# A change to a kernel

A Trainium2 kernel in raw Bass. Each change is traced through the code before it is run; then its result is given, and at the end why.

## The inputs

From the reference program:

~~~python
kernel_name = 'mk_hybrid_d1_jaxref_r8_fc5d6f'
~~~

The reference program's inputs, by name, type and shape:

~~~text
L0_attn_a_x: float32 [1, 2048, 128]
L0_attn_a_adaptive_scale: float32 [16]
L0_attn_a_Wq: float32 [1024, 128]
L0_attn_a_bq: float32 [1024]
L0_attn_a_Wk: float32 [1024, 128]
L0_attn_a_bk: float32 [1024]
L0_attn_a_Wv: float32 [1024, 128]
L0_attn_a_bv: float32 [1024]
L0_attn_a_Wo: float32 [128, 1024]
L0_attn_a_bo: float32 [128]
L0_attn_a_gamma: float32 [128]
L0_attn_a_beta: float32 [128]
L0_attn_b_w_aq: float32 [128, 8, 128]
L0_attn_b_w_ak: float32 [128, 8, 128]
L0_attn_b_w_av: float32 [128, 8, 128]
L0_attn_b_w_ao: float32 [8, 128, 128]
L0_ffn_W1: float32 [128, 512]
L0_ffn_b1: float32 [512]
L0_ffn_W2: float32 [512, 128]
L0_ffn_b2: float32 [128]
~~~

## The kernel

This version passes the check below. Parts that the changes do not touch are left out, as marked.

~~~python
from contextlib import ExitStack
import numpy as np
import concourse.bass as bass
from concourse import mybir
F32 = mybir.dt.float32
F32R = mybir.dt.float32r
F16 = mybir.dt.float16
I32 = mybir.dt.int32
ALU = mybir.AluOpType
ACT = mybir.ActivationFunctionType
X_AXIS = mybir.AxisListType.X
P = 128
T = 2048
D = 128
TILES = T // P
BLK = 512
BLOCKS = T // BLK
BT = BLK // P
EPS = 1e-5
HA, DA = 16, 64
SCALE_A = DA ** -0.5
ITER_A = HA // 2
UNITS_A = 2 * BLOCKS
STEPS_A = TILES // 2
G_A = UNITS_A * STEPS_A
SLOTS_A = 4
LAG_A = 3
PR_SLOTS = 3
HEAD_STEPS = (0, 4)
# ... lines 30 to 36 left out
HB, DB = 8, 128
# ... lines 38 to 45 left out
SLOTS_B = 4
PR_SLOTS_B = 3
INTER = 512
CH = INTER // P
SETTLE = [("y", 0), ("y", 1), ("y", 2), ("x", 0), ("x", 1), ("y", 3), ("x", 2), ("x", 3)]
SLOTS_LN = 8
LIFT = float(np.log(2.0 ** 8))
ROW_UNIT = 2.0 ** 15
# ... lines 54 to 56 left out
G_B = 2 * sum(steps_b(q) for q in range(BLOCKS))
def ring_items_a(ul, step, first, last):
    hs, qb = divmod(ul, BLOCKS)
# ... lines 60 to 69 left out
    if not (last and hs == 1) and qb < 3 and step in HEAD_STEPS:
        part = HEAD_STEPS.index(step)
# ... lines 72 to 103 left out
def ring_items_b(ul, step, first, last):
    hs, qb = divmod(ul, BLOCKS)
    items = []
    for item in ITEMS_OF_PLAN_B[qb, step]:
# ... lines 108 to 110 left out
        if item[0] in ("turned", "output") and first and ul == 0:
            continue
        items.append(item)
    if last and ul == UNITS_B - 1 and step in SETTLED_STEPS:
        items.append(("settled", SETTLED_STEPS.index(step)))
    return items
def target_unit(ul, target):
    hs, qb = divmod(ul, BLOCKS)
    return (hs + (target < qb)) * BLOCKS + target
def count_items(items_of, units, steps_of, last=False):
    return sum(len(items_of(ul, s, False, last)) for ul in range(units) for s in range(steps_of(ul)))
RING_A = count_items(ring_items_a, UNITS_A, lambda ul: STEPS_A)
# ... lines 123 to 129 stand in the diff
def number_items_a():
    table, n = {}, LEAD_A
    for it in range(ITER_A):
        for ul in range(UNITS_A):
            for step in range(STEPS_A):
                items = ring_items_a(ul, step, it == 0, it == ITER_A - 1)
                table[(it * UNITS_A + ul) * STEPS_A + step] = [(n + i, item) for i, item in enumerate(items)]
                n += len(items)
    assert n == END_A - 2
    return table
ITEMS_A = number_items_a()
def last_values_item(head):
    if head == 0:
        return BLOCKS + 1
    return max(n for g in range((head - 1) * BLOCKS * STEPS_A, head * BLOCKS * STEPS_A)
# ... lines 145 to 151 stand in the diff
            items_at[g].append((n, item))
            if item[0] == "rows":
                rows_of[it * UNITS_B + target_unit(ul, item[1])] = n
            elif item[0] == "values":
                values_of[it * 2 + ul // BLOCKS + 1] = n
            n += 1
    return items_at, rows_of, values_of, n
# ... lines 159 to 170 left out
def build(nc, x, adaptive_scale, Wq, bq, Wk, bk, Wv, bv, Wo, bo, gamma, beta,
          w_aq, w_ak, w_av, w_ao, W1, b1, W2, b2, rope_cos, rope_sin, out):
    ctx = ExitStack()
    with ctx:
        def sb(name, shape, dt=F32):
            return ctx.enter_context(nc.sbuf_tensor(name, shape, dt))
        def pb(name, shape):
            return ctx.enter_context(nc.psum_tensor(name, shape, F32))
        def sem(name):
            return ctx.enter_context(nc.semaphore(name))
        X = sb("X", [P, TILES, D])
        XN = sb("XN", [P, TILES, D])
        XNT = sb("XNT", [P, T])
        VP = sb("VP", [P, 2, TILES, VCOL], F16)
        PAB = sb("PAB", [P, TILES * VB])
        PBUF = sb("PBUF", [P, 3 * 2 * BLK])
# ... lines 187 to 192 stand in the diff
        b_up = sb("b_up", [P, 3 * HB])
        b_down = sb("b_down", [P, 3 * HB])
        exp_scale_b = sb("exp_scale_b", [P, HB])
        lifts_b = sb("lifts_b", [P, HB])
        RAW = sb("RAW", [P, 4 * HA * DA])
        PR = sb("PR", [P, 2, 2 * BLK])
        VF = sb("VF", [P, 2, BLK])
        F = sb("F", [P, 2, BLK])
        HS = sb("HS", [P, BLOCKS, BLK], F16)
        LS = sb("LS", [P, BLOCKS, BLK], F16)
# ... lines 203 to 214 left out
        AT = sb("AT", [P, BLK])
        AB = sb("AB", [P, BT, DB])
        SHARED = sb("SHARED", [P, max(HA * WCOL + HA + 8 * D + T, 2 * T + HB * D)])
# ... lines 218 to 221 left out
        bo_b = sb("bo_b", [P, D])
        gamma_b = sb("gamma_b", [P, D])
        beta_b = sb("beta_b", [P, D])
        b2_b = sb("b2_b", [P, D])
        b1c = sb("b1c", [P, CH])
        eps = sb("eps", [P, 1])
        stats = sb("stats", [P, BT, 6])
# ... lines 229 to 234 stand in the diff
        rden = sb("rden", [P, BT])
        ones_f = sb("ones_f", [P, P])
        bv_col = sb("bv_col", [P, HA // 2])
        vsum = sb("vsum", [P, 1])
# ... lines 239 to 242 left out
        KH16, KL16, QH16, QL16 = ([sb(f"{name}16_{i}", [P, T], F16) for i in range(2)]
# ... lines 244 to 256 left out
        QKB = SHARED[:, HA * WCOL:HA * WCOL + HA]
# ... lines 258 to 260 left out
        XH, XL = XNT[:, 0:T // 2].bitcast(F16), XNT[:, T // 2:T].bitcast(F16)
        COS = SHARED[:, 0:T]
        SIN = SHARED[:, T:2 * T]
        WAO = SHARED[:, 2 * T:2 * T + HB * D].rearrange("p (h c) -> p h c", c=D)
        WQKB = RAW[:, 0:HB * 2 * DB].rearrange("p (h a c) -> p h a c", a=2, c=DB)
        WVB = RAW[:, HB * 2 * DB:HB * 3 * DB].rearrange("p (h c) -> p h c", c=DB)
        half_ab = SLOTS_A * BLK
        PA = PAB[:, 0:half_ab].bitcast(F16).rearrange("p (s q) -> p s q", s=SLOTS_A)
        PB = PAB[:, half_ab:2 * half_ab].bitcast(F16).rearrange("p (s q) -> p s q", s=SLOTS_A)
        VBS = PAB[:, :].bitcast(F16).rearrange("p (a t c) -> p a t c", a=2, c=VB)
        w_scaled = PAB[:, half_ab:2 * half_ab].rearrange("p (h c) -> p h c", c=P)
        bv_wide = PAB[:, 0:8 * P].rearrange("p (j c) -> p j c", c=P)
        PRA = [PR[:, 0, :], PR[:, 1, :], VF[:, :, :].rearrange("p a q -> p (a q)")]
        PRB = [PR[:, 0, 0:BLK], PR[:, 0, BLK:2 * BLK], PBUF[:, 4 * BLK:5 * BLK]]
# ... lines 275 to 280 stand in the diff
        mask_raw = F[:, 0, 0:2 * P].rearrange("p (a c) -> p a c", a=2)
        ST = [pb(f"ST{i}", [P, 2 * BLK]) for i in range(2)]
        RING = [pb(f"RING{i}", [P, BLK]) for i in range(2)]
        OO = pb("OO", [P, 2 * BLK])
        O = [OO[:, 0:BLK], OO[:, BLK:2 * BLK]]
        RING3 = [RING[0], RING[1], O[1]]
        QUARTER = [ST[i // 2][:, (i % 2) * BLK:(i % 2 + 1) * BLK] for i in range(4)]
        SB = [QUARTER[0], QUARTER[1]]
        OB = [(O[0], QUARTER[2]), (O[1], QUARTER[2])]
        TURN_B = [O[0], QUARTER[0], QUARTER[1], O[0]]
        RING3B = [RING[0], RING[1], QUARTER[3]]
# ... lines 292 to 301 left out
        wb_high = sem("wb_high")
        wb_low = sem("wb_low")
        p_low_ready_b = sem("p_low_ready_b")
        vb_high = sem("vb_high")
        const_r = sem("const_r")
        chain = sem("chain")
        pchain = sem("pchain")
# ... lines 309 to 314 stand in the diff
        xnt_put = sem("xnt_put")
        xnt_ready = sem("xnt_ready")
        wt_put = sem("wt_put")
# ... lines 318 to 339 left out
        bweights = sem("bweights")
        hid_put = sem("hid_put")
        hid_ready = sem("hid_ready")
        ffn_put = sem("ffn_put")
# ... lines 344 to 347 left out
        def phase(n):
            s = Phase()
            s.ring_put = sem(f"ring_put_{n}")
            s.ring_taken = sem(f"ring_taken_{n}")
            s.rope_summed = sem(f"rope_summed_{n}")
            s.high_ready = sem(f"high_ready_{n}")
            s.operands_ready = sem(f"operands_ready_{n}")
# ... lines 355 to 361 left out
        sa, sbb = phase("a"), phase("b")
        def wait(eng, s, value):
            if not isinstance(value, int) or value > 0:
                eng.wait_ge(s, value)
        def move_queries(eng, hs, blk):
            q = slice(blk * BLK, (blk + 1) * BLK)
            high, low = HS[:, blk, :], LS[:, blk, :]
            for dst, src in ((QL16[hs][0:DA, q], high[0:DA, :]), (QL16[hs][DA:P, q], low[0:DA, :]),
                             (QH16[hs][DA:P, q], high[0:DA, :])):
                eng.dma_start(dst, src).then_inc(parts_moved[blk], 16)
        def move_keys(eng, hs, blk):
            q = slice(blk * BLK, (blk + 1) * BLK)
            high, low = HS[:, blk, :], LS[:, blk, :]
# ... lines 375 to 423 left out
        def _(pool):
            tick = [0]
            def link(ins):
                tick[0] += 1
                ins.then_inc(pchain, 1)
                pool.wait_ge(pchain, tick[0])
# ... lines 430 to 443 left out
            for i in range(2):
                pool.memset(QH16[i][0:DA, :], 0.0)
                link(pool.memset(KL16[i][0:DA, :], 0.0))
                ins = pool.memset(KL16[i][0:BT, :], ROW_UNIT)
            ins.then_inc(consts, 1)
            pool.memset(VP[:, :, :, 0:V1_AT], 1.0).then_inc(ones_set, 1)
            for i in range(4):
                pool.wait_ge(wh_ready, i + 1)
                pool.tensor_tensor(WL[:, i * 4:i * 4 + 4, 0:P], w_scaled[:, i * 4:i * 4 + 4, :],
                                   WH[:, i * 4:i * 4 + 4, 0:P], ALU.subtract).then_inc(wl_ready, 1)
# ... lines 454 to 456 left out
            pool.tensor_tensor(bv_wide, bv_col[:, :].unsqueeze(2).broadcast_to((P, 8, P)),
                               vup[:, 0:1].unsqueeze(2).broadcast_to((P, 8, P)), ALU.mult).then_inc(bv_ready, 1)
            def p_low(step, g):
                pool.wait_ge(sa.exps, g + 1)
                wait(pool, sa.pv, g - SLOTS_A + 1)
# ... lines 462 to 466 left out
            pool.tensor_tensor(XN[:, :, :], XN[:, :, :], bo_b[:, :].unsqueeze(1).broadcast_to((P, TILES, D)),
                               ALU.add).then_inc(xbo, 1)
            pool.tensor_tensor(X[:, :, :], X[:, :, :], beta_b[:, :].unsqueeze(1).broadcast_to((P, TILES, D)),
                               ALU.add).then_inc(xbo, 1)
# ... lines 471 to 473 left out
            def scale_weights_b(head):
# ... lines 475 to 479 left out
                pool.tensor_tensor(wb_tmp[:, head % 2, 2 * DB:3 * DB], WVB[:, head, :],
                                   b_up[:, at:at + 1].broadcast_to((P, DB)), ALU.mult).then_inc(wb_put, 1)
            def low_weights_b(head):
                pool.wait_ge(wb_high, head + 1)
                pool.tensor_tensor(WLB[:, head, :], wb_tmp[:, head % 2, :], WHB[:, head, :], ALU.subtract
                                   ).then_inc(wb_low, 1)
            for head in range(2):
                scale_weights_b(head)
            for b in range(BLOCKS):
                if b == 3:
                    for head in range(2):
                        low_weights_b(head)
                pool.wait_ge(y_applied, b + 1)
# ... lines 493 to 513 stand in the diff
                c0 = max(0, step - BT * (ul % BLOCKS)) * P
                pool.wait_ge(sbb.exps, g + 1)
                wait(pool, sbb.pv, g - SLOTS_B + 1)
                pool.tensor_tensor(PAL[:, g % SLOTS_B, c0:BLK], PRB[g % PR_SLOTS_B][:, c0:BLK],
                                   PAH[:, g % SLOTS_B, c0:BLK], ALU.subtract).then_inc(p_low_ready_b, 1)
                prepared = it * 2 + ul // BLOCKS + 2
                if prepared < HB and (ul % BLOCKS, step) == (2, 7):
                    scale_weights_b(prepared)
# ... lines 522 to 530 stand in the diff
                act.wait_ge(var_ready, n + 1)
                slot = n % SLOTS_LN
                act.activation(std[:, slot, :], meanvar[:, slot, :, 1], ACT.Sqrt, bias=eps[:, :]
                               ).then_inc(std_ready, 1)
            def transposed_block(n, bank):
                act.wait_ge(xnt_put, n + 1)
                b = n % BLOCKS
                act.activation(XNT[:, b * BLK:(b + 1) * BLK], bank, ACT.Copy).then_inc(xnt_ready, 1)
# ... lines 539 to 542 left out
            for half in range(2):
                act.activation(PAB[:, half * 8 * P:(half + 1) * 8 * P].rearrange("p (h c) -> p h c", c=P),
                               wqk_raw[:, half * 8:half * 8 + 8, :], ACT.Square, scale=16.0).then_inc(squared, 1)
# ... lines 546 to 548 left out
            def high_block(n, bank):
                act.wait_ge(xnt_put, n + 1)
                q = slice(n % BLOCKS * BLK, (n % BLOCKS + 1) * BLK)
                act.activation(XH[:, q], bank[:, :], ACT.Copy).then_inc(xh_ready, 1)
# ... lines 553 to 558 left out
            for b in range(2):
                high_block(2 + b, O[b])
                act.wait_ge(sa.ring_taken, b + 1)
                move_keys(act, 0, b)
            act.wait_ge(vscale_ready, 2)
            for i in range(2):
                act.wait_ge(wt_put, 4 + i + 1)
                act.activation(WH[:, i * 8:(i + 1) * 8, WV_AT:WCOL], QUARTER[i].rearrange("p (a c) -> p a c", c=DA),
                               ACT.Copy, scale=vup[:, 0:1]).then_inc(wv_high, 1)
            for b in range(2, BLOCKS):
                act.wait_ge(sa.ring_taken, b + 1)
                move_keys(act, 0, b)
            for i in range(2):
                act.wait_ge(wt_put, 6 + i + 1)
                act.activation(WoT[:, i * 4:i * 4 + 4, :], QUARTER[2 + i].rearrange("p (a c) -> p a c", c=P),
                               ACT.Copy, scale=vdown[:, 0:1]).then_inc(wt_act, 1)
            for g in range(ITER_A * G_A):
                u, step = divmod(g, STEPS_A)
                wait(act, p_low_ready, g - PR_SLOTS + 1)
                act.wait_ge(sa.scores, g + 1)
                head = u // BLOCKS
                scale = exp_scale[:, head:head + 1]
                act.activation(PRA[g % PR_SLOTS], ST[step % 2][:, :], ACT.Exp, scale=scale)
                wait(act, sa.pv, g - SLOTS_A + 1)
                act.activation(PA[:, step % SLOTS_A, :], ST[step % 2][:, :], ACT.Exp, scale=scale
                               ).then_inc(sa.exps, 1)
                if u == 1 and step in (1, 3, 5):
                    act.wait_ge(bweights, 48)
# ... lines 587 to 645 stand in the diff
                c0 = max(0, step - BT * qb) * P
                scale = exp_scale_b[:, head:head + 1]
                wait(act, p_low_ready_b, g - PR_SLOTS_B + 1)
                act.wait_ge(sbb.scores, g + 1)
                act.activation(PRB[g % PR_SLOTS_B][:, c0:BLK], SB[g % 2][:, c0:BLK], ACT.Exp, scale=scale)
                wait(act, sbb.pv, g - SLOTS_B + 1)
                act.activation(PAH[:, g % SLOTS_B, c0:BLK], SB[g % 2][:, c0:BLK], ACT.Exp, scale=scale
                               ).then_inc(sbb.exps, 1)
                for n, item in ITEMS_B[g]:
                    if item[0] == "values":
                        values_high_b(1 - hs, item[1], RING3B[n % 3], n)
                if head + 2 < HB and (qb, step) == (2, 10):
                    high_weights_b(head + 2)
                if g == len(PLACES_B) - TILES + 3:
# ... lines 660 to 666 stand in the diff
            deviations(4 * BLOCKS + 2)
            relus(1, 0)
            deviations(4 * BLOCKS + 3)
            relus(1, 1)
            for b in range(2, BLOCKS):
                last_block(b)
                relus(1, b)
        @block.vector
        def _(dve):
            tick = [0]
            def link(ins):
                ins.then_inc(chain, 1)
                tick[0] += 1
                dve.wait_ge(chain, tick[0])
            def statistics(n, b, src):
                for i in range(BT):
                    ins = dve.bn_stats(stats[:, i, :], src[:, b * BT + i, :])
                link(ins)
                for i in range(BT):
                    ins = dve.bn_aggr(meanvar[:, n % SLOTS_LN, i, :], stats[:, i, :])
                ins.then_inc(var_ready, 1)
            def normalise(n, b, src=X, signal=xn_ready):
                slot = n % SLOTS_LN
                dve.wait_ge(std_ready, n + 1)
                dve.reciprocal(rstd[:, slot, :], std[:, slot, :]).then_inc(rstd_ready, 1)
                dve.wait_ge(rstd_ready, n + 1)
                for i in range(BT):
                    ins = dve.tensor_scalar(XN[:, b * BT + i, :], src[:, b * BT + i, :], meanvar[:, slot, i, 0:1],
                                            rstd[:, slot, i:i + 1], ALU.subtract, ALU.mult)
                ins.then_inc(signal, 1)
# ... lines 697 to 752 left out
            def low_block(count, b, bank):
                dve.wait_ge(xh_ready, count)
                q = slice(b * BLK, (b + 1) * BLK)
                dve.tensor_tensor(XL[:, q], bank[:, :], XH[:, q], ALU.subtract).then_inc(xnt_ready, 1)
# ... lines 757 to 764 left out
            def take_projected_a(head, blk, bank, item):
                dve.wait_ge(sa.ring_put, item + 1)
                wait(dve, parts_moved[blk], head * MOVES * 16)
                bias = QKB[:, head:head + 1]
# ... lines 769 to 800 left out
            def take_turned(s, bank, item):
                dve.wait_ge(s.ring_put, item + 1)
                dve.tensor_copy(AT[:, :], bank[:, :]).then_inc(s.ring_taken, 1)
# ... lines 804 to 808 left out
            def sum_squares_b(i):
                dve.wait_ge(b_squared, i + 1)
                src = PBUF[:, i * 8 * DB:(i + 1) * 8 * DB].rearrange("p (h c) -> p h c", c=DB)
# ... lines 812 to 840 left out
            def normalise_a(ul, units_done):
                hs, qb = divmod(ul, BLOCKS)
                dve.wait_ge(sa.pv, units_done * STEPS_A)
                o = O[0][:, 0:BT * V2_AT].rearrange("p (q c) -> p q c", c=V2_AT)
                link(dve.reciprocal(rden[:, :], o[:, :, 0]))
                dve.tensor_tensor(A2[:, qb * BT:(qb + 1) * BT, hs * DA:(hs + 1) * DA], o[:, :, V1_AT:V2_AT],
                                  rden[:, :].unsqueeze(2).broadcast_to((P, BT, DA)), ALU.mult
                                  ).then_inc(a2_ready, 1)
# ... lines 849 to 865 left out
            dve.tensor_tensor(bo_b[:, :], bo_b[:, :], QUARTER[2][:, 0:D], ALU.add).then_inc(bo_ready, 1)
# ... lines 867 to 875 left out
            for g in range(ITER_A * G_A):
# ... lines 877 to 882 left out
                for n, item in ITEMS_A[g]:
# ... lines 884 to 897 left out
                    else:
                        take_output(sa, bank, n, XN, (qb - 1) % BLOCKS)
            def settle(*places):
                for i in places:
                    what, b = SETTLE[i]
                    if what == "x":
                        a = X[:, b * BT:(b + 1) * BT, :]
                        dve.wait_ge(y_ready, b + 1)
                        link(dve.tensor_tensor(a, a, XN[:, b * BT:(b + 1) * BT, :], ALU.add))
                    else:
# ... lines 908 to 936 stand in the diff
                wait(dve, sbb.operands_ready, index - 1)
                s, r = j % 2, bank
                q = slice(j // 2 * BLK, (j // 2 + 1) * BLK)
                half = DB // 2
                dve.tensor_tensor(F[:, s, :], r[:, :], COS[:, q], ALU.mult)
                dve.tensor_tensor(SWAP[0:half, s, :], r[half:P, :], SIN[0:half, q], ALU.mult)
                dve.tensor_tensor(SWAP[half:P, s, :], r[0:half, :], SIN[half:P, q], ALU.mult
                                  ).then_inc(sbb.ring_taken, 1)
            def normalise_b(ul, steps_done):
# ... lines 946 to 949 left out
                link(dve.reciprocal(rden[:, 3:4], fourth[:, 0:1]))
                dve.tensor_scalar(AB[:, 3, :], fourth[:, V1B_AT:V2B_AT], rden[:, 3:4], None, ALU.mult
                                  ).then_inc(sbb.fourth_taken, 1)
                dve.tensor_tensor(AB[:, 0:3, :], o[:, :, V1B_AT:V2B_AT],
                                  rden[:, 0:3].unsqueeze(2).broadcast_to((P, 3, DB)), ALU.mult
                                  ).then_inc(sbb.o_taken, 1)
            def take_values_b(hs, part, bank, item, count):
                dve.wait_ge(vb_high, count)
# ... lines 958 to 986 stand in the diff
                n = ROWS_LEAD_B + 1 + i
                take_max(sbb, RING3B[n % 3], n, qt, c, BLK if c < 1 else (qt + 1) * P, 2, i == 2 * BT - 1, 0)
            take_rows(sbb, RING3B[(LEAD_B - 1) % 3], LEAD_B - 1, MROW[0:BT, 1, :])
            def last_ln(b):
                dve.wait_ge(var_ready, 4 * BLOCKS + b)
                statistics(4 * BLOCKS + b, b, X)
            def take_settled(b, bank, item):
                dve.wait_ge(sbb.ring_put, item + 1)
                dve.tensor_copy(XNT[:, b * BLK:(b + 1) * BLK], bank[:, :]).then_inc(sbb.ring_taken, 1)
            for g, (it, ul, step) in enumerate(PLACES_B):
# ... lines 997 to 999 left out
                if place == 1:
                    dve.wait_ge(sbb.ring_taken, output_of_last_head_b(1) + 1)
# ... lines 1002 to 1028 left out
            dve.wait_ge(sbb.ring_taken, n)
# ... lines 1030 to 1034 left out
            dve.wait_ge(sbb.ring_taken, n + 2)
# ... lines 1036 to 1040 left out
        def _(pe):
            def turn_block(n, b, bank):
                for i in range(BT):
                    ins = pe.transpose(bank[:, i * P:(i + 1) * P], XN[:, b * BT + i, :], ident[:, :])
# ... lines 1045 to 1048 left out
            for i in range(8):
# ... lines 1050 to 1065 left out
                src = (wqk_raw, wqk_raw, wqk_raw, wqk_raw, wv_raw, wv_raw, wo_raw, wo_raw)[i]
                at = (i if i < 4 else i % 2) * 4
                for j in range(4):
                    ins = pe.transpose(bank[:, j * P:(j + 1) * P], src[:, at + j, :], ident[:, :])
                ins.then_inc(wt_put, 1)
            def claim(s, item):
                wait(pe, s.ring_taken, item - 2)
# ... lines 1073 to 1082 left out
            def values_a(half, item, head):
# ... lines 1084 to 1086 left out
                for t in range(8):
# ... lines 1088 to 1091 left out
                    ins = pe.matmul(bank, XL[:, m], wh, start=False, stop=True)
# ... lines 1093 to 1116 left out
            def turned(s, bank, item, src, units_done):
# ... lines 1118 to 1120 left out
                for i in range(BT):
                    ins = pe.transpose(bank[:, i * P:(i + 1) * P], src[:, i, :], ident[:, :])
                ins.then_inc(s.ring_put, 1)
            def output(s, bank, item, w, turned_item):
                claim(s, item)
                pe.wait_ge(s.ring_taken, turned_item + 1)
                for i in range(BT):
                    ins = pe.matmul(bank[:, i * D:(i + 1) * D], AT[:, i * P:(i + 1) * P], w, start=True, stop=True)
# ... lines 1129 to 1142 left out
            for j in range(8):
                ins = pe.matmul(QUARTER[2][:, 0:D], bv_wide[:, j, :], WoT[:, j, :], start=(j == 0), stop=(j == 7))
# ... lines 1145 to 1152 left out
            def pv_a(g, j):
# ... lines 1154 to 1160 left out
                for qt in range(BT):
                    at = j * BLK + qt * P
                    high, low = PA[:, step % SLOTS_A, at:at + P], PB[:, step % SLOTS_A, at:at + P]
# ... lines 1164 to 1167 left out
                    ins = pe.matmul(o, low, v[:, 0:V2_AT], start=False, stop=(m == TILES - 1),
# ... lines 1169 to 1171 left out
            def output_a(item, turned_item, pair):
                claim_a(item)
                pe.wait_ge(sa.ring_taken, turned_item + 1)
                for i in range(BT):
                    ins = pe.matmul(RING3[item % 3][:, i * D:(i + 1) * D], AT[:, i * P:(i + 1) * P], WoT[:, pair, :],
                                    start=True, stop=True)
                ins.then_inc(sa.ring_put, 1)
            def turned_a(item, qb, units_done):
                claim_a(item)
                pe.wait_ge(a2_ready, units_done)
                for i in range(BT):
                    ins = pe.transpose(RING3[item % 3][:, i * P:(i + 1) * P], A2[:, qb * BT + i, :], ident[:, :])
# ... lines 1184 to 1204 left out
            for g in range(ITER_A * G_A):
# ... lines 1206 to 1212 left out
                for j in range(2):
# ... lines 1214 to 1216 left out
                    ins = pe.matmul(tile, KL16[hs][:, keys], QH16[hs][:, q], start=False, stop=True)
# ... lines 1218 to 1241 left out
            def hidden_part(r, b, j):
                wait(pe, hid_ready, (r * BLOCKS + b - 1) * CH + j + 1)
                pe.matmul(QUARTER[j], W1s[:, j * P:(j + 1) * P], XNT[:, b * BLK:(b + 1) * BLK], start=True,
                          stop=True).then_inc(hid_put, 1)
            def hidden(r, b):
                pe.wait_ge(xnt_ready, BLOCKS + b + 1 if r == 0 else 3 * BLOCKS + b - 1)
                for j in range(CH):
                    hidden_part(r, b, j)
            def turn_x(n):
                pe.wait_ge(xn_ready, n + 1)
                wait(pe, xnt_ready, n)
                turn_block(n, n % BLOCKS, O[0])
            def ffn_out(r, b):
                wait(pe, x_ready, r * BLOCKS + b)
                pe.wait_ge(hid_ready, (r * BLOCKS + b + 1) * CH)
                for i in range(BT):
                    for j in range(CH):
                        ins = pe.matmul(O[1][:, i * D:(i + 1) * D], HID[b % 2][:, j, i * P:(i + 1) * P],
                                        W2s[:, j, :], start=(j == 0), stop=(j == CH - 1))
                ins.then_inc(ffn_put, 1)
# ... lines 1262 to 1272 left out
            def project_b(j, bank, item, head):
                claim(sbb, item)
                pe.wait_ge(wb_low, head + 1)
                q = slice(j // 2 * BLK, (j // 2 + 1) * BLK)
                w = slice(j % 2 * DB, (j % 2 + 1) * DB)
                pe.matmul(bank[:, :], WHB[:, head, w], XH[:, q], start=True, stop=False)
                pe.matmul(bank[:, :], WLB[:, head, w], XH[:, q], start=False, stop=False)
                pe.matmul(bank[:, :], WHB[:, head, w], XL[:, q], start=False, stop=True).then_inc(sbb.ring_put, 1)
            def values_b(part, bank, item, head):
                claim(sbb, item)
                pe.wait_ge(wb_low, head + 1)
                wh, wl = WHB[:, head, 2 * DB:3 * DB], WLB[:, head, 2 * DB:3 * DB]
                for t in range(BT):
                    m = slice((part * BT + t) * P, (part * BT + t + 1) * P)
                    v = bank[:, t * DB:(t + 1) * DB]
                    pe.matmul(v, XH[:, m], wh, start=True, stop=False)
                    pe.matmul(v, XH[:, m], wl, start=False, stop=False)
                    ins = pe.matmul(v, XL[:, m], wh, start=False, stop=True)
                ins.then_inc(sbb.ring_put, 1)
            def max_b(hs, qb, i, c, bank, item, head):
                if (i, c) == (0, 0):
                    pe.wait_ge(sbb.operands_ready, head * 2 * BLOCKS + 2 * (qb + 1))
                claim(sbb, item)
                width = BLK if c < qb else (i + 1) * P
                at = qb * BLK + i * P
                if c == qb:
                    pe.matmul(bank[:, i * P:(i + 1) * P], mask_ident[:, :], later_keys[:, :], start=True, stop=True)
                pe.matmul(bank[:, 0:width], QH16[hs][:, at:at + P], KH16[hs][:, c * BLK:c * BLK + width],
                          start=(c < qb), stop=True, skip_group_check=True).then_inc(sbb.ring_put, 1)
# ... lines 1302 to 1324 stand in the diff
            def scores_b(g):
                it, ul, step = PLACES_B[g]
                hs, qb = divmod(ul, BLOCKS)
                if step == 0:
                    pe.wait_ge(sbb.ring_taken, ROWS_OF_B[it * UNITS_B + ul] + 1)
                wait(pe, sbb.exps, g - 1)
                keys = slice(step * P, (step + 1) * P)
# ... lines 1332 to 1343 left out
            def pv_b(g, half):
                it, ul, step = PLACES_B[g]
                hs, qb = divmod(ul, BLOCKS)
                if half == 0:
                    if step == 0:
                        pe.wait_ge(sbb.ring_taken, VALUES_OF_B[it * 2 + hs] + 1)
                        wait(pe, sbb.o_taken, it * UNITS_B + ul - 1)
                    pe.wait_ge(p_low_ready_b, g + 1)
                v = VBS[:, hs, step, :]
                for qt in range(max(2 * half, step - BT * qb), 2 * half + 2):
                    if step == 0 and qt == 3:
                        wait(pe, sbb.fourth_taken, it * UNITS_B + ul)
# ... lines 1356 to 1358 left out
                    high, low = PAH[:, g % SLOTS_B, tile], PAL[:, g % SLOTS_B, tile]
# ... lines 1360 to 1363 left out
                    ins = pe.matmul(o, low, v[:, 0:V2B_AT], start=False, stop=(step == BT * qb + qt),
                                    skip_group_check=True)
                if half == 1:
                    ins.then_inc(sbb.pv, 1)
            def settled_b(item, b):
                claim(sbb, item)
                pe.wait_ge(xn_ready, 3 * BLOCKS + b + 1)
                for i in range(BT):
                    ins = pe.transpose(RING3B[item % 3][:, i * P:(i + 1) * P], XN[:, b * BT + i, :], ident[:, :])
                ins.then_inc(sbb.ring_put, 1)
# ... lines 1374 to 1441 left out
def rope_tables():
    half = DB // 2
# ... lines 1444 to 1465 left out
~~~

## The check

Each version is built for the chip and then run in the instruction-level simulator with its race detector on. The run must end, and the outputs must be finite and agree with the reference within bounds. A version can fail by a data race, a semaphore race, a deadlock, NaN or inf, wrong values, a read of memory that it has not written, or a refusal by the build. The simulator fills memory that was never written with NaN and refuses most reads of bytes that still belong to an earlier tile.

## Change 1, to the kernel above

~~~diff
--- before.py
+++ after.py
@@ -123,7 +123,9 @@
 RING_A_LAST = count_items(ring_items_a, UNITS_A, lambda ul: STEPS_A, last=True)
 LEAD_A = BLOCKS + 2 + 16 + 1 + 4
 ROWS_LEAD = BLOCKS + 2 + 16
-ROWS_LEAD_B = 3 * BLOCKS + BT
+PROJECT_AT = (0, 4, 9, 14)
+VALUES_AT = (8, 13, 18, 19)
+ROWS_LEAD_B = 5 * BLOCKS + BT
 LEAD_B = ROWS_LEAD_B + 1 + 2 * BT + 1
 SKIP = 2
 END_A = LEAD_A - SKIP + 1 + (ITER_A - 1) * RING_A + RING_A_LAST + 2
@@ -145,7 +147,7 @@
                for n, item in ITEMS_A[g] if item[0] == "values")
 PLACES_B = [(it, ul, step) for it in range(ITER_B) for ul in range(UNITS_B) for step in range(steps_b(ul % BLOCKS))]
 def number_items_b():
-    items_at, rows_of, values_of, n = {}, {0: ROWS_LEAD_B, 1: LEAD_B - 1}, {0: 3 * BLOCKS - 1}, LEAD_B
+    items_at, rows_of, values_of, n = {}, {0: ROWS_LEAD_B, 1: LEAD_B - 1}, {0: VALUES_AT[BLOCKS - 1]}, LEAD_B
     for g, (it, ul, step) in enumerate(PLACES_B):
         items_at[g] = []
         for item in ring_items_b(ul, step, it == 0, it == ITER_B - 1):
@@ -187,6 +189,7 @@
         WHB = sb("WHB", [P, HB, 3 * DB], F16)
         WLB = sb("WLB", [P, HB, 3 * DB], F16)
         wb_tmp = sb("wb_tmp", [P, 2, 3 * DB])
+        swapped_b = sb("swapped_b", [P, 2, 2, DB], F16)
         b_sums = sb("b_sums", [P, 3 * HB])
         b_bound = sb("b_bound", [P, 3 * HB])
         b_exp = sb("b_exp", [P, 3 * HB])
@@ -229,6 +232,7 @@
         meanvar = sb("meanvar", [P, SLOTS_LN, BT, 2])
         std = sb("std", [P, SLOTS_LN, BT])
         rstd = sb("rstd", [P, SLOTS_LN, BT])
+        shift = sb("shift", [P, SLOTS_LN, BT])
         maxes = sb("maxes", [P, BT, BLOCKS])
         negmax = sb("negmax", [P, BT])
         negparts = sb("negparts", [P, BT])
@@ -275,6 +279,9 @@
         PAH = PBUF[:, 0:2 * BLK].bitcast(F16).rearrange("p (s q) -> p s q", s=SLOTS_B)
         PAL = PBUF[:, 2 * BLK:4 * BLK].bitcast(F16).rearrange("p (s q) -> p s q", s=SLOTS_B)
         SWAP = PR[:, 1, :].rearrange("p (s q) -> p s q", s=2)
+        HSF = HS[:, :, :].rearrange("p a q -> p (a q)").bitcast(F32).rearrange("p (s q) -> p s q", s=2)
+        F_LEAD = [F[:, 0, :], F[:, 1, :], VF[:, 0, :], VF[:, 1, :]]
+        SWAP_LEAD = [SWAP[:, 0, :], SWAP[:, 1, :], HSF[:, 0, :], HSF[:, 1, :]]
         HID = [VP[:, :, :, :].rearrange("p a t c -> p (a t c)")[:, 0:2 * CH * BLK].bitcast(F32),
                PAB[:, 0:CH * BLK]]
         HID = [h.rearrange("p (j q) -> p j q", j=CH) for h in HID]
@@ -309,6 +316,9 @@
         var_ready = sem("var_ready")
         std_ready = sem("std_ready")
         rstd_ready = sem("rstd_ready")
+        shift_ready = sem("shift_ready")
+        swapped_ready = sem("swapped_ready")
+        xb2 = sem("xb2")
         y_applied = sem("y_applied")
         y_ready = sem("y_ready")
         xn_ready = sem("xn_ready")
@@ -493,21 +503,32 @@
                 y = XN[:, b * BT:(b + 1) * BT, :]
                 pool.tensor_tensor(y, y, gamma_b[:, :].unsqueeze(1).broadcast_to((P, BT, D)), ALU.mult
                                    ).then_inc(y_ready, 1)
-            def rope_sum_b(j, item):
+            def add_b2(r, b):
+                pool.wait_ge(xn_ready, (1 + 2 * r) * BLOCKS + b + 1)
+                a = X[:, b * BT:(b + 1) * BT, :]
+                pool.tensor_tensor(a, a, b2_b[:, :].unsqueeze(1).broadcast_to((P, BT, D)), ALU.add).then_inc(xb2, 1)
+            half = DB // 2
+            for part, src in enumerate((WHB, WLB)):
+                two = src[:, 0, 0:2 * DB].rearrange("p (a c) -> p a c", c=DB)
+                pool.tensor_copy(swapped_b[:, part, :, 0:half], two[:, :, half:DB])
+                pool.tensor_copy(swapped_b[:, part, :, half:DB], two[:, :, 0:half]).then_inc(swapped_ready, 1)
+            for b in range(BLOCKS):
+                add_b2(0, b)
+            def rope_sum_b(j, item, f, swap):
                 pool.wait_ge(sbb.ring_taken, item + 1)
-                s = j % 2
-                pool.tensor_tensor(F[:, s, :], F[:, s, :], SWAP[:, s, :], ALU.add).then_inc(sbb.rope_summed, 1)
-            def low_b(hs, j, index):
+                pool.tensor_tensor(f, f, swap, ALU.add).then_inc(sbb.rope_summed, 1)
+            def low_b(hs, j, index, f):
                 q = slice(j // 2 * BLK, (j // 2 + 1) * BLK)
                 high, low = ((QH16, QL16), (KH16, KL16))[j % 2]
                 pool.wait_ge(sbb.high_ready, index + 1)
-                pool.tensor_tensor(low[hs][:, q], F[:, j % 2, :], high[hs][:, q], ALU.subtract
+                pool.tensor_tensor(low[hs][:, q], f, high[hs][:, q], ALU.subtract
                                    ).then_inc(sbb.operands_ready, 1)
             for b in range(BLOCKS):
+                for i in range(2):
+                    j = 2 * b + i
+                    rope_sum_b(j, PROJECT_AT[b] + 2 * i + 1, F_LEAD[j % 4], SWAP_LEAD[j % 4])
                 for j in (2 * b, 2 * b + 1):
-                    rope_sum_b(j, j)
-                for j in (2 * b, 2 * b + 1):
-                    low_b(0, j, j)
+                    low_b(0, j, j, F_LEAD[j % 4])
             pool.wait_ge(x_ready, BLOCKS)
             pool.memset(VBS[:, :, :, 0:V1B_AT], 1.0).then_inc(ones_set, 1)
             for g, (it, ul, step) in enumerate(PLACES_B):
@@ -522,9 +543,11 @@
                 if prepared < HB and (ul % BLOCKS, step) == (3, 0):
                     low_weights_b(prepared)
                 for head, n, j in projects_before(g, 1):
-                    rope_sum_b(j, n)
+                    rope_sum_b(j, n, F[:, j % 2, :], SWAP[:, j % 2, :])
                 for head, n, j in projects_before(g, 4):
-                    low_b((head + 1) % 2, j, (head + 1) * 2 * BLOCKS + j)
+                    low_b((head + 1) % 2, j, (head + 1) * 2 * BLOCKS + j, F[:, j % 2, :])
+            for b in range(BLOCKS):
+                add_b2(1, b)
         @block.scalar
         def _(act):
             def deviations(n):
@@ -587,59 +610,96 @@
                     part = slice(step // 2 * 8 * DB, (step // 2 + 1) * 8 * DB)
                     act.activation(PBUF[:, part], RAW[:, part], ACT.Square, scale=float(np.sqrt(D))
                                    ).then_inc(b_squared, 1)
+            def relu(r, b, j):
+                n = (r * BLOCKS + b) * CH + j
+                act.wait_ge(hid_put, n + 1)
+                wait(act, ffn_put, r * BLOCKS + b - 1)
+                act.activation(HID[b % 2][:, j, :], QUARTER[j], ACT.Relu, bias=b1c[:, j:j + 1]
+                               ).then_inc(hid_ready, 1)
             def relus(r, b):
                 for j in range(CH):
-                    n = (r * BLOCKS + b) * CH + j
-                    act.wait_ge(hid_put, n + 1)
-                    wait(act, ffn_put, r * BLOCKS + b - 1)
-                    act.activation(HID[b % 2][:, j, :], QUARTER[j], ACT.Relu, bias=b1c[:, j:j + 1]
-                                   ).then_inc(hid_ready, 1)
+                    relu(r, b, j)
             def high_weights_b(head):
                 act.wait_ge(wb_put, head + 1)
                 act.activation(WHB[:, head, :], wb_tmp[:, head % 2, :], ACT.Copy).then_inc(wb_high, 1)
-            for i in range(3):
-                deviations(BLOCKS + i)
+            def normalise(n, b, src, signal):
+                slot = n % SLOTS_LN
+                act.wait_ge(shift_ready, n - BLOCKS + 1)
+                for i in range(BT):
+                    ins = act.activation(XN[:, b * BT + i, :], src[:, b * BT + i, :], ACT.Identity,
+                                         bias=shift[:, slot, i:i + 1], scale=rstd[:, slot, i:i + 1])
+                ins.then_inc(signal, 1)
+            def normalise_settled(i):
+                what, b = SETTLE[i]
+                normalise(BLOCKS + i, b, *((XN, y_applied) if what == "y" else (X, xn_ready)))
+            deviations(BLOCKS)
+            deviations(BLOCKS + 1)
+            normalise_settled(0)
+            deviations(BLOCKS + 2)
+            normalise_settled(1)
+            normalise_settled(2)
             for head in range(2):
                 high_weights_b(head)
-            for i in range(3, 5):
-                deviations(BLOCKS + i)
+            deviations(BLOCKS + 3)
+            deviations(BLOCKS + 4)
+            normalise_settled(3)
+            deviations(BLOCKS + 5)
+            normalise_settled(4)
             transposed_block(BLOCKS, O[0][:, :])
-            for i in range(5, 7):
-                deviations(BLOCKS + i)
+            deviations(BLOCKS + 6)
+            normalise_settled(5)
+            normalise_settled(6)
             transposed_block(BLOCKS + 1, O[0][:, :])
-            deviations(BLOCKS + 7)
             act.wait_ge(fw_in, 48)
             relus(0, 0)
+            deviations(BLOCKS + 7)
             transposed_block(BLOCKS + 2, O[0][:, :])
+            normalise_settled(7)
             relus(0, 1)
             transposed_block(BLOCKS + 3, O[0][:, :])
             relus(0, 2)
             deviations(3 * BLOCKS)
-            relus(0, 3)
+            relu(0, 3, 0)
+            normalise(3 * BLOCKS, 0, X, xn_ready)
+            for j in range(1, CH):
+                relu(0, 3, j)
             deviations(3 * BLOCKS + 1)
-            def high_part_b(hs, j, index, scores_before):
+            def high_part_b(hs, j, index, scores_before, f):
                 act.wait_ge(sbb.rope_summed, index + 1)
                 wait(act, sbb.scores, scores_before)
                 q = slice(j // 2 * BLK, (j // 2 + 1) * BLK)
                 high = (QH16, KH16)[j % 2]
-                act.activation(high[hs][:, q], F[:, j % 2, :], ACT.Copy).then_inc(sbb.high_ready, 1)
-            high_block(2 * BLOCKS, TURN_B[0])
-            deviations(3 * BLOCKS + 2)
-            high_block(2 * BLOCKS + 1, TURN_B[1])
-            high_block(2 * BLOCKS + 2, TURN_B[2])
-            for j in range(2):
-                high_part_b(0, j, j, 0)
-            deviations(3 * BLOCKS + 3)
-            high_block(2 * BLOCKS + 3, TURN_B[3])
-            for j in range(2, 2 * BLOCKS):
-                high_part_b(0, j, j, 0)
+                act.activation(high[hs][:, q], f, ACT.Copy).then_inc(sbb.high_ready, 1)
             def values_high_b(hs, part, bank, item):
                 act.wait_ge(sbb.ring_put, item + 1)
                 act.activation(VBS[:, hs, part * BT:(part + 1) * BT, V1B_AT:V2B_AT],
                                bank[:, :].rearrange("p (t c) -> p t c", c=DB), ACT.Copy).then_inc(vb_high, 1)
-            for part in range(BLOCKS):
-                n = 2 * BLOCKS + part
+            def lead_part(j):
+                high_part_b(0, j, j, 0, F_LEAD[j % 4])
+            def lead_values(part):
+                n = VALUES_AT[part]
                 values_high_b(0, part, RING3B[n % 3], n)
+            high_block(2 * BLOCKS, TURN_B[0])
+            normalise(3 * BLOCKS + 1, 1, X, xn_ready)
+            deviations(3 * BLOCKS + 2)
+            normalise(3 * BLOCKS + 2, 2, X, xn_ready)
+            high_block(2 * BLOCKS + 1, TURN_B[1])
+            lead_part(0)
+            lead_part(1)
+            deviations(3 * BLOCKS + 3)
+            high_block(2 * BLOCKS + 2, TURN_B[2])
+            normalise(3 * BLOCKS + 3, 3, X, xn_ready)
+            lead_part(2)
+            lead_values(0)
+            lead_part(3)
+            high_block(2 * BLOCKS + 3, TURN_B[3])
+            lead_part(4)
+            lead_values(1)
+            lead_part(5)
+            lead_part(6)
+            lead_values(2)
+            lead_values(3)
+            lead_part(7)
             for g, (it, ul, step) in enumerate(PLACES_B):
                 hs, qb = divmod(ul, BLOCKS)
                 head = it * 2 + hs
@@ -660,7 +720,8 @@
                     for b in range(2):
                         deviations(4 * BLOCKS + b)
                 for phead, n, j in projects_before(g, 3):
-                    high_part_b((phead + 1) % 2, j, (phead + 1) * 2 * BLOCKS + j, phead * (G_B // 2))
+                    high_part_b((phead + 1) % 2, j, (phead + 1) * 2 * BLOCKS + j, phead * (G_B // 2),
+                                F[:, j % 2, :])
             def last_block(b):
                 act.wait_ge(xnt_put, 3 * BLOCKS + b - 1)
                 act.activation(XNT[:, b * BLK:(b + 1) * BLK], O[0][:, :], ACT.Copy).then_inc(xnt_ready, 1)
@@ -908,29 +969,36 @@
                         dve.wait_ge(sa.ring_taken, END_A if b == 3 else END_A - 2)
                     dve.wait_ge(var_ready, BLOCKS + i)
                     statistics(BLOCKS + i, b, X if what == "x" else XN)
-            def normalise_settled(i):
-                what, b = SETTLE[i]
-                normalise(BLOCKS + i, b, *((XN, y_applied) if what == "y" else (X, xn_ready)))
-            settle(0, 1, 2)
-            for i in range(3):
-                normalise_settled(i)
+            def scale_and_shift(n):
+                slot = n % SLOTS_LN
+                dve.wait_ge(std_ready, n + 1)
+                dve.reciprocal(rstd[:, slot, :], std[:, slot, :]).then_inc(rstd_ready, 1)
+                dve.wait_ge(rstd_ready, n + 1)
+                dve.scalar_tensor_tensor(shift[:, slot, :], meanvar[:, slot, :, 0], -1.0, rstd[:, slot, :],
+                                         ALU.mult, ALU.mult).then_inc(shift_ready, 1)
+            settle(0, 1)
+            scale_and_shift(BLOCKS)
+            settle(2)
+            scale_and_shift(BLOCKS + 1)
+            scale_and_shift(BLOCKS + 2)
+            normalise_a(UNITS_A - 1, ITER_A * UNITS_A)
             settle(3)
-            normalise_a(UNITS_A - 1, ITER_A * UNITS_A)
-            normalise_settled(3)
+            take_turned(sa, RING3[(END_A - 2) % 3], END_A - 2)
             settle(4)
-            take_turned(sa, RING3[(END_A - 2) % 3], END_A - 2)
-            normalise_settled(4)
+            scale_and_shift(BLOCKS + 3)
             take_output(sa, RING3[(END_A - 1) % 3], END_A - 1, XN, BLOCKS - 1)
-            settle(5, 6)
-            normalise_settled(5)
-            normalise_settled(6)
+            settle(5)
+            scale_and_shift(BLOCKS + 4)
+            settle(6)
+            scale_and_shift(BLOCKS + 5)
+            scale_and_shift(BLOCKS + 6)
             settle(7)
-            normalise_settled(7)
+            scale_and_shift(BLOCKS + 7)
             def take_ffn(r, b):
+                dve.wait_ge(xb2, r * BLOCKS + b + 1)
                 dve.wait_ge(ffn_put, r * BLOCKS + b + 1)
                 a = X[:, b * BT:(b + 1) * BT, :]
-                link(dve.tensor_tensor(a, a, O[1][:, :].rearrange("p (a c) -> p a c", c=D), ALU.add))
-                dve.tensor_tensor(a, a, b2_b[:, :].unsqueeze(1).broadcast_to((P, BT, D)), ALU.add
+                dve.tensor_tensor(a, a, O[1][:, :].rearrange("p (a c) -> p a c", c=D), ALU.add
                                   ).then_inc(x_ready, 1)
             def take_projected_b(j, bank, item, index):
                 dve.wait_ge(sbb.ring_put, item + 1)
@@ -958,29 +1026,45 @@
                 v = VBS[:, hs, part * BT:(part + 1) * BT, :]
                 dve.tensor_tensor(v[:, :, V2B_AT:VB], bank[:, :].rearrange("p (t c) -> p t c", c=DB),
                                   v[:, :, V1B_AT:V2B_AT], ALU.subtract).then_inc(sbb.ring_taken, 1)
-            for b in range(BLOCKS):
+            def settle_ffn(b):
                 take_ffn(0, b)
                 dve.wait_ge(x_ready, b + 1)
                 dve.wait_ge(var_ready, 3 * BLOCKS + b)
                 statistics(3 * BLOCKS + b, b, X)
-                if b == 2:
-                    dve.wait_ge(bweights, 16 * 6)
-                if b >= 2:
-                    low_block(BLOCKS + b - 1, b - 2, TURN_B[b - 2])
-                    for j in (2 * b - 4, 2 * b - 3):
-                        take_projected_b(j, RING3B[j % 3], j, j)
-                if b != 1:
-                    for i in ((0,), (), (1, 2), (3,))[b]:
-                        normalise(3 * BLOCKS + i, i)
-            for b in range(2, BLOCKS):
-                low_block(BLOCKS + b + 1, b, TURN_B[b])
-                for j in (2 * b, 2 * b + 1):
-                    take_projected_b(j, RING3B[j % 3], j, j)
-            for part in range(BLOCKS):
-                n = 2 * BLOCKS + part
+                scale_and_shift(3 * BLOCKS + b)
+            def take_block_b(b):
+                for i in range(2):
+                    j, item = 2 * b + i, PROJECT_AT[b] + 2 * i
+                    q = slice(b * BLK, (b + 1) * BLK)
+                    dve.wait_ge(sbb.ring_put, item + 1)
+                    wait(dve, sbb.operands_ready, j - 3)
+                    dve.tensor_tensor(F_LEAD[j % 4], RING3B[item % 3][:, :], COS[:, q], ALU.mult
+                                      ).then_inc(sbb.ring_taken, 1)
+                    dve.wait_ge(sbb.ring_put, item + 2)
+                    dve.tensor_tensor(SWAP_LEAD[j % 4], RING3B[(item + 1) % 3][:, :], SIN[:, q], ALU.mult
+                                      ).then_inc(sbb.ring_taken, 1)
+            def take_lead_values(part):
+                n = VALUES_AT[part]
                 take_values_b(0, part, RING3B[n % 3], n, part + 1)
+            settle_ffn(0)
+            settle_ffn(1)
+            low_block(BLOCKS + 1, 0, TURN_B[0])
+            settle_ffn(2)
+            dve.wait_ge(bweights, 16 * 6)
+            take_block_b(0)
+            low_block(BLOCKS + 2, 1, TURN_B[1])
+            settle_ffn(3)
+            low_block(BLOCKS + 3, 2, TURN_B[2])
+            take_block_b(1)
+            take_lead_values(0)
+            low_block(BLOCKS + 4, 3, TURN_B[3])
+            take_block_b(2)
+            take_lead_values(1)
+            take_block_b(3)
+            take_lead_values(2)
+            take_lead_values(3)
             for i in range(BT):
-                n = 3 * BLOCKS + i
+                n = 5 * BLOCKS + i
                 take_max(sbb, RING3B[n % 3], n, i, 0, (i + 1) * P, 1, i == BT - 1, 0)
             take_rows(sbb, RING3B[ROWS_LEAD_B % 3], ROWS_LEAD_B, MROW[0:BT, 0, :])
             for i, (qt, c) in enumerate(max_items_b(1)):
@@ -1302,23 +1386,39 @@
             def turn_x_b(b):
                 pe.wait_ge(xn_ready, 2 * BLOCKS + b + 1)
                 turn_block(2 * BLOCKS + b, b, TURN_B[b])
+            def project_lead(b):
+                pe.wait_ge(xnt_ready, 2 * BLOCKS + b + 1)
+                q = slice(b * BLK, (b + 1) * BLK)
+                for i in range(2):
+                    item = PROJECT_AT[b] + 2 * i
+                    project_b(2 * b + i, RING3B[item % 3], item, 0)
+                    claim(sbb, item + 1)
+                    bank = RING3B[(item + 1) % 3]
+                    high, low = swapped_b[:, 0, i, :], swapped_b[:, 1, i, :]
+                    pe.matmul(bank[:, :], high, XH[:, q], start=True, stop=False)
+                    pe.matmul(bank[:, :], low, XH[:, q], start=False, stop=False)
+                    pe.matmul(bank[:, :], high, XL[:, q], start=False, stop=True).then_inc(sbb.ring_put, 1)
+            def values_lead(part):
+                n = VALUES_AT[part]
+                values_b(part, RING3B[n % 3], n, 0)
             turn_x(8)
             ffn_out(0, 2)
-            for b in range(BLOCKS):
-                pe.wait_ge(xnt_ready, 2 * BLOCKS + b + 1)
-                for j in (2 * b, 2 * b + 1):
-                    project_b(j, RING3B[j % 3], j, 0)
-                if b == 0:
-                    ffn_out(0, 3)
-                    turn_x_b(1)
-                    turn_x_b(2)
-                if b == 1:
-                    turn_x_b(3)
-            for part in range(BLOCKS):
-                n = 2 * BLOCKS + part
-                values_b(part, RING3B[n % 3], n, 0)
+            pe.wait_ge(hid_ready, BLOCKS * CH)
+            pe.wait_ge(swapped_ready, 2)
+            project_lead(0)
+            turn_x_b(1)
+            ffn_out(0, 3)
+            turn_x_b(2)
+            project_lead(1)
+            values_lead(0)
+            turn_x_b(3)
+            project_lead(2)
+            values_lead(1)
+            project_lead(3)
+            values_lead(2)
+            values_lead(3)
             for i in range(BT):
-                n = 3 * BLOCKS + i
+                n = 5 * BLOCKS + i
                 max_b(0, 0, i, 0, RING3B[n % 3], n, 0)
             rows(sbb, RING3B[ROWS_LEAD_B % 3], ROWS_LEAD_B, 0)
             pe.wait_ge(ones_set, 2)
~~~

### Trace

1. Hunks in order.
- Constants: `PROJECT_AT`, `VALUES_AT`, `ROWS_LEAD_B` 16→24, so `LEAD_B` 26→34. `number_items_b` seeds `values_of` with 19.
- New `swapped_b` (1024 B per partition) and `shift` (128 B).
- Views: `HSF` on HS, `F_LEAD` on F and VF, `SWAP_LEAD` on SWAP and HSF.
- Semaphores `shift_ready`, `swapped_ready`, `xb2`.
- Pool: `add_b2`, swap copies, `rope_sum_b`/`low_b` taking views.
- ACT: `relu`, `normalise` on ACT, new lead order.
- DVE: `scale_and_shift`, `take_ffn` with one add, `take_block_b`, new lead order.
- PE: `project_lead`, `values_lead`, new lead order.

2. Ring numbering. PE issues project 0 (items 0-3), project 1 (4-7), values 0 (8), project 2 (9-12), values 1 (13), project 3 (14-17), values 18 and 19. DVE takes in that same order. Twenty items equal 5*BLOCKS, then four maxes 20-23, rows 24, eight maxes 25-32, rows 33 = `LEAD_B - 1`. `claim` waits for item-2, so item 3 waits for 1, the release of RING[0]. Numbers agree. The bank phase in the main loop moves by 8 mod 3 = 2; the tail where QUARTER[3] returns to `hidden_part` is partly left out and cannot be judged.

3. First use of QUARTER[3] (item 2). Does relu(0,3,3) still read it? `pe.wait_ge(hid_ready, BLOCKS * CH)` is 16, all relus of round 0. Closed. `turn_x_b(1)` and `(2)` into QUARTER[0] and [1] come after the same wait. `turn_x_b(3)` reuses O[0] after `project_lead(0)` waited xnt_ready 9, the low_block of block 0.

4. Lead buffers. HS holds 4*512 fp16 = 1024 fp32, so `HSF` is two times 512. j=4 rewrites F_LEAD[0] after operands_ready 1, which is `low_b(0)`, the last reader; j=7 waits 4. SWAP_LEAD is read by `rope_sum_b` before that. VF was PRA[2]; its readers precede the sa.pv total that DVE waits for in `normalise_a`. In the main loop index 8 waits 7 while F[:,0] was last used by j=4 (needs 5). Holds.

5. Rotation arithmetic. `swapped_b[..., 0:half]` takes columns half:DB, so out partitions 0:half hold the old upper half, multiplied by SIN[0:half]; this is the old SWAP product. The three matmuls accumulate one full bank, first with start=True. Values agree.

6. Normalisation. shift = mean * -1 * rstd; ACT gives rstd*x + shift. shift_ready counts from n=4: n=12 waits 9, the ninth `scale_and_shift`. `rstd_ready` is waited by DVE itself before rstd is read. The slot of n=12 (4) was last read by ACT normalise(4), which precedes the relus that `take_ffn` depends on through ffn_put. The activation takes [P,1] bias and scale, which the Trainium skill allows on ScalarE.

7. Does the ACT/DVE interleaving deadlock? x0 needs y_ready 1: normalise(4) after deviations 4 and 5, both from settle(0,1). settle(6) needs y_ready 3, from normalise(6). ss11 needs deviations(11) after relus(0,0), fed by transposed_block(4). ss12 needs deviations(12) after relus(0,2), which needs ffn_put 1 only. turn_x(8) needs normalise(12), after relu(0,3,0). high_block(9) needs turn_x_b(1), after project_lead(0), whose items DVE takes after settle_ffn(2), whose deviations(14) precede high_block(9). settle_ffn(3) needs deviations(15), after lead_part(1), fed by items 0-3. values 18 and 19 precede lead_part(7) without depending on it. No cycle in the printed lines; 1262-1272 on PE are left out.

8. b2. add_b2(0,b) waits xn_ready 5+b, ACT's read of X block b; DVE waits xb2 before adding O[1]. Round 1 waits 13+b, the count that `settled_b` uses for the last norm. Ordered.

9. `swapped_b` inputs. Question: is each source complete when Pool copies it? Part 0 reads `WHB[:, 0, 0:2 * DB]`, written by ACT; Pool itself waited `wb_high` in `low_weights_b`. Part 1 reads `WLB[:, 0, 0:2 * DB]`, written by Pool in `low_weights_b(0)` with `.then_inc(wb_low, 1)`. Who waits for wb_low? In the printed lines only PE, in `project_b` and `values_b`. Between the write and the copy Pool runs `low_weights_b(1)`, `wait_ge(y_applied, 4)`, the block-3 gamma multiply, and the part 0 copies. y_applied 4 comes from ACT normalise(9), fed by DVE's statistics and by the gather of wh weights before it; nothing on that path waits for wb_low. low_weights_b(1) waits wb_high 2, which ACT raises from wb_put, again not wb_low.

10. Does Pool's queue order close step 9? The queue is issued in order, but issue is not completion. The Trainium skill warns that a GpSimd instruction's completion gates only what waits on its semaphore and does not hold back the next Pool instruction. Its stated stale case is data from another core's partitions; here each core reads its own 16 partitions, so stale bytes on silicon are unlikely. The check, however, asks for an ordering. The surrounding code treats same-engine hazards as needing one: `link(pool.memset(KL16[i][0:DA, :], 0.0))` puts a Pool self-wait before the overlapping memset of the same partitions, DVE waits its own x_ready before `statistics`, and `rstd_ready` is a self-wait. The new WLB read is the one dependent Pool access in the printed diff with neither a self-wait nor a trip through another engine.

11. Other Pool pairs by comparison: `low_b` after `rope_sum_b` goes through ACT's high_ready; `low_weights_b` after `scale_weights_b` goes through wb_put and wb_high; `add_b2` after the beta add goes through DVE and xn_ready. PE reads `swapped_b` after swapped_ready 2. These are closed, which isolates step 9.

12. PAB reuse. VBS part 0 overlaps HID[1], read by ffn_out(0,3); PE issues that before values_lead(0), whose ring_put ACT waits for. Closed.

13. Weighing. The lead order, ring counts and arithmetic hold. The one open place is the Pool read-after-write on WLB[:, 0], unordered on every schedule, since no wait that covers that write stands before the copy. Values would probably be right, so a report by the race detector is the likely form. The remaining doubt is whether same-core Pool order satisfies that detector. Forecast: a data race on WLB at the swap copies.

Verdict before the run: it fails with a data race (chance of passing: 32 in 100).

### Result

The version failed with a data race.

~~~text
RaceCondition: Single-core race (core 0)
READ(WLB) without proper synchronization with prior op WRITE(WLB) which is Pool instruction #549, but this READ is only synchronized with Pool instructions through #548.
Prior Instruction I-2174 :  PL TensorTensor wait:S[wb_high]>=1 out=[dt.float16@WLB_set:[[3072, 128], [1, 384]]] in=[dt.float32@wb_tmp_set:[[768, 128], [1, 384]], dt.float16@WHB_set:[[3072, 128], [1, 384]]] op=AluOpType.subtract  update:S[wb_low]++1
Current Instruction I-2181 :  PL TensorCopy out=[dt.float16@swapped_b_set+256:[[512, 128], [128, 2], [1, 64]]] in=[dt.float16@WLB_set+64:[[3072, 128], [128, 2], [1, 64]]] 
~~~

## Trying a fix

Step 9 of the trace found this fault: I-2174 is `low_weights_b(0)`, Pool instruction #549, and I-2181 is the first part-1 copy, from `WLB`, synchronized only through #548. Pool must wait on `wb_low` before copying; the count 2 covers both preceding low-weight writes.

~~~diff
--- before.py
+++ after.py
@@ -509,4 +509,5 @@
                 pool.tensor_tensor(a, a, b2_b[:, :].unsqueeze(1).broadcast_to((P, BT, D)), ALU.add).then_inc(xb2, 1)
             half = DB // 2
+            pool.wait_ge(wb_low, 2)
             for part, src in enumerate((WHB, WLB)):
                 two = src[:, 0, 0:2 * DB].rearrange("p (a c) -> p a c", c=DB)
~~~

Both `wb_low` increments are issued by Pool before the new wait, so it must end, and it orders the WLB writes before the copies. Later increments come after it in Pool's order, so no semaphore race is added and no space is used. The remaining risk is a second fault in the reordered lead or the changed ring phase, where some lines are left out. Chance of passing: 77 in 100.

The patched version passed the check.

The run confirms that a Pool wait on `wb_low` ahead of the copies cures the fault; the patched version was not run on a chip. Count 2 orders more than needed: the copies read head 0 only, so 1 would do. "Pool must wait on `wb_low`" is too strong: a `pchain` wait that covers the write would also order it.

## Why change 1 failed

The rule, from the message, is that a Pool read of bytes that Pool wrote needs a synchronisation covering that write; queue order does not count. Before the change the printed readers of `WLB` were PE's matmuls in `project_b` and `values_b`, both behind a wait on `wb_low`.

Pool's other waits cover only a little less. The block-2 `y_ready` likely comes back through DVE's `settle(6)`, ACT's `deviations(10)` and `y_applied` 4, which stops just short of the write.

Chip harm is not settled. Both operands start at partition 0, so each core reads what it wrote itself. The Trainium skill's GPSIMD page gives stale reads for partitions written by a different core. Several other Pool instructions lie between the pair.

The trace in hindsight. Step 9 decided it, with the right buffer and pair and the missing Pool wait. Step 10 rightly held that queue order does not satisfy the check, and the message settles the doubt left in step 13.

Step 7 has the right count of `ffn_put`, but "which needs ffn_put 1 only" is false as a list of all the waits: `relu` also waits `hid_put`, 9 to 12 for that block. Step 9 is false in "the gather of wh weights before it": ACT's normalise(9) waits `shift_ready`, 6, and no gather feeds it.

Steps 2 and 7 leaned on left-out lines and said so. The patched version's pass supports their closing without deadlock in the simulator. No second fault showed.

To carry over. When a change adds a Pool read of a buffer that Pool itself wrote earlier, look for a Pool wait, direct or through another engine, that covers that very write; a chain that covers the instruction before it is not enough.
